# A change to a kernel

A Trainium2 kernel in raw Bass. Each change is traced through the code before it is run; then its result is given, and at the end why.

## The inputs

From the reference program:

~~~python
kernel_name = 'mk_pixart_seq_d1_seqx_r2_338e10'
~~~

The reference program's inputs, by name, type and shape:

~~~text
x: float32 [1, 4096, 512]
ctx_1024: float32 [1, 3202, 512]
cond_1024: float32 [1, 512]
L0_xcond_Wq: float32 [512, 512]
L0_xcond_bq: float32 [512]
L0_xcond_Wkv: float32 [512, 1024]
L0_xcond_bkv: float32 [1024]
L0_xcond_Wp: float32 [512, 512]
L0_xcond_bp: float32 [512]
L0_xcond_Wss_q: float32 [512, 1024]
L0_xcond_bss_q: float32 [1024]
L0_xcond_Wss_kv: float32 [512, 1024]
L0_xcond_bss_kv: float32 [1024]
~~~

## The kernel

This version passes the check below. Parts that the changes do not touch are left out, as marked.

~~~python
from contextlib import ExitStack
import concourse.bass as bass
from concourse import mybir
P = 128
F32 = mybir.dt.float32
I32 = mybir.dt.int32
ALU = mybir.AluOpType
ACT = mybir.ActivationFunctionType
AX_X = mybir.AxisListType.X
AX_XY = mybir.AxisListType.XY
RMAX = bass.bass_isa.ReduceOp.max
ds = bass.ds
# ... lines 13 to 16 left out
def cross_attention(nc, x, ctx, cond, Wq, bq, Wkv, bkv, Wp, bp, Wss_q, bss_q, Wss_kv, bss_kv, out):
    _, LQ, H = x.shape
    LKV = ctx.shape[1]
    DH = H // NH
    FT = H // P
    HG = P // DH
    NG = NH // HG
    QB = 512
    HB = QB // 2
    NB = LQ // QB
    TPB = QB // P
    NT = LKV // P
    TAIL = LKV - NT * P
    CT = 5
    NC = NT // CT
    KB = -(-LKV // QB)
    RING = 3
    PR = 5
    ADDS = NT - 1
    UNITS = NG * NB
    SCALE = float(DH) ** -0.5
    LT = P + TAIL
    assert DH == 32 and HG == 4 and NG == 4 and TAIL * HG <= 32 and NT % PR == 0 and NT % CT == 0
    assert LKV - (KB - 1) * QB == LT and KB == NB - 1 and KB % 2 == 1 and NT == 25
# ... lines 41 to 58 left out
    def rows_of(h):
        return slice(h * DH, (h + 1) * DH)
    def halves_of(half):
        return slice(half * HB, (half + 1) * HB)
    def attention():
        with ExitStack() as st:
            def sb(name, shape, dt=F32):
                return st.enter_context(nc.sbuf_tensor(name, shape, dt))
            def sem(name):
                return st.enter_context(nc.semaphore(name))
# ... lines 69 to 74 left out
            ks = sb("ks", [P, NT * P])
            vg = sb("vg", [P, NT, P])
# ... lines 77 to 86 left out
            ones = sb("ones", [P, DH])
# ... lines 88 to 99 left out
            s_max = sb("s_max", [P, NG])
            g_max = sb("g_max", [P, NG])
            shift = sb("shift", [P, NG])
            shift_t = sb("shift_t", [P, 1])
            p_tail = sb("p_tail", [P, QB])
            l_sb = sb("l_sb", [P, QB])
            r_sb = sb("r_sb", [P, QB])
            l_blk = sb("l_blk", [P, QB * NH // P])
            l_t = sb("l_t", [P, 2, QB * NH // P])
            l_a = sb("l_a", [P, QB * NH // P])
            l_c = sb("l_c", [P, QB * NH // P])
            r_blk = sb("r_blk", [P, QB * NH // P])
            l_tops = sb("l_tops", [P, 2, NB + 1])
            l_top = sb("l_top", [P, 2])
            l_ok = sb("l_ok", [P, 3])
            o_all = sb("o_all", [P, NG, QB])
            arena = sb("arena", [P, 14 * W])
            def part(i):
# ... lines 118 to 125 stand in the diff
            y_sb = part(11).rearrange("p (j f) -> p j f", j=TPB)
            wkv = arena[:, 0:2 * W].rearrange("p (t n) -> p t n", t=FT)
            wss_kv = arena[:, 2 * W:4 * W].rearrange("p (t n) -> p t n", t=FT)
            wss_q = arena[:, 4 * W:6 * W].rearrange("p (t n) -> p t n", t=FT)
            ct = [part(6 + i).rearrange("p (t q) -> p t q", t=FT) for i in range(2)]
            cin = [part(8 + i).rearrange("p (j f) -> p j f", j=TPB) for i in range(2)]
            k_st = [part(10 + i).rearrange("p (t q) -> p t q", t=FT) for i in range(2)]
            v_st = [part(12 + i).rearrange("p (j f) -> p j f", j=TPB) for i in range(2)]
            bank = st.enter_context(nc.psum_tensor("bank", [P, 8, 512], F32))
            consts = sem("consts")
            fills = sem("fills")
            cond_in = sem("cond_in")
            bss_in = sem("bss_in")
            bp_in = sem("bp_in")
            bias_in = sem("bias_in")
            wss_in = [sem(f"wss_in{i}") for i in range(2)]
            wkv_in = [sem(f"wkv_in{i}") for i in range(2)]
            wq_in = sem("wq_in")
# ... lines 144 to 163 left out
            v_out = [sem(f"v_out{i}") for i in range(2)]
# ... lines 165 to 167 left out
            e_done = sem("e_done")
            pv_done = sem("pv_done")
            p_added = sem("p_added")
            job_done = sem("job_done")
            job_taken = sem("job_taken")
# ... lines 173 to 189 left out
            SEQ = [("c", 0), ("c", 1), ("x", 0)] + [("c", c) for c in range(2, KB)]
# ... lines 191 to 204 left out
            V_JOBS = 2 + 2 + TPB * (KB - 1) + 2
            OUT_CUTS = (0, 176, 344, QB)
            def schedule():
# ... lines 208 to 221 left out
                            if b > 0:
                                jobs.extend(("y", b - 1, 0, i) for i in range(2))
                        else:
                            if b > 0:
                                jobs.append(("y", b - 1, g, 0))
                            jobs.append(("l", u - 1))
                            if b > 0:
                                jobs.extend(("y", b - 1, g, i) for i in (1, 2))
                            if b + 1 < NB:
                                jobs.extend(("q", b + 1, g - 1, i) for i in range(2))
                        jobs.append(("o", u))
                jobs.append(("l", UNITS - 1))
                return {job: n for n, job in enumerate(jobs)}
            JOB = schedule()
            def o_bank(u):
                return 6 + u % 2
            def side_bank(u):
# ... lines 239 to 248 stand in the diff
                return slice(i * HB, (i + 1) * HB) if j == 0 else slice(OUT_CUTS[i], OUT_CUTS[i + 1])
            def y_last(b, j):
                return JOB["y", b, j, 1 if j == 0 else 2]
            x_items = 2 * NT + 1
            x_kt = kt[:, 0, 0:HG * TAIL]
            x_vt = vt[0:TAIL * HG, 0, :]
            x_qs = [qs[:, i, :] for i in range(2)]
            x_tail = [p_tail[0:TAIL * HG, :], qs[0:TAIL * HG, 2, :]]
            x_o = o_all[:, 0, :]
            x_blk = ones_blk[0:TAIL * HG, :, :]
            x_zero = shift[:, 0:1]
            m_row = r_sb
            row_tail = kt[:, 1, 0:HG * TAIL]
            row1 = bv_b[:, 0:P]
            m_part = ss_row[:, 0, 0:3 * HG * TPB].rearrange("p (a b) -> p a b", b=3)
            m_col = ss_row[:, 1, 0:HG * TPB]
            l_all = bss_b[:, :, :].rearrange("p a b -> p (a b)")
            r_all = xt[:, 0, :]
            x_ring, x_ops, x_lps = bank[:, 0:2 * RING, :], bank[:, 6, :], bank[:, 7, :]
            e_o = [part(i).rearrange("p (g q) -> p g q", g=NG) for i in (0, 1)]
            e_r = [part(i).rearrange("p (g q) -> p g q", g=NG) for i in (2, 3)]
            e_on = [part(i).rearrange("p (g q) -> p g q", g=NG) for i in (4, 5)]
            e_x = [part(i).rearrange("p (j f) -> p j f", j=TPB) for i in (6, 7)]
            e_y = [part(i).rearrange("p (j f) -> p j f", j=TPB) for i in (8, 9)]
# ... lines 273 to 304 left out
            class Unit:
                def __init__(self, G, half, par):
                    self.G, self.par = G, par
                    self.b = 2 * half + par
                    self.u = G * NB + self.b
                    self.use = G * (NB // 2) + half
            def scores_done(U, n):
                return U.u * x_items + n + 1
            def units(eng):
                with eng.Fori(0, NG) as g:
                    with eng.Fori(0, NB // 2) as half:
                        for par in range(2):
                            yield g, Unit(g, half, par)
# ... lines 318 to 321 left out
            def exact_sync(sp):
# ... lines 323 to 325 left out
                def load_keys(g):
# ... lines 327 to 332 left out
                    for h in range(HG):
                        sp.dma_start(x_kt[rows_of(h), h * TAIL:(h + 1) * TAIL],
                                     k_dram[ds(g * P + h * DH, DH), NT * P:LKV]).then_inc(x_tail_in, 16)
                        sp.dma_start(x_vt[TAIL * h:TAIL * (h + 1), h * DH:(h + 1) * DH],
                                     v_dram[NT * P:LKV, ds(g * P + h * DH, DH)]).then_inc(x_tail_in, 16)
# ... lines 338 to 344 left out
                with sp.Fori(0, NG) as g:
                    load_keys(g)
                    with sp.Fori(0, NB // 2) as half:
                        for par in range(2):
                            U = Unit(g, half, par)
# ... lines 350 to 352 left out
                sp.wait_ge(x_o_out, START + 16 * UNITS)
                sp.wait_ge(x_l_out, START + 16 * UNITS)
# ... lines 355 to 358 left out
                for i, par, b in exact_blocks(sp):
# ... lines 360 to 362 left out
                    for j in range(HG):
                        src = r_dram[:, cols].rearrange("(g j) q -> j g q", j=HG)[j:j + 1, :, :]
                        sp.dma_start(e_r[par][rows_of(j), :, :], src.broadcast_to([DH, NG, QB])).then_inc(x_or_in[par], 16)
# ... lines 366 to 390 left out
            def exact_tensor(pe):
                def scores(U, t, first=False):
                    if not first:
                        pe.wait_ge(x_e_done, U.u * x_items + 2 * t - 1)
                    for h in range(HG):
                        n, i = divmod(2 * t * 2 + h, 2)
                        mm = nc.tensor.matmul(x_ring[:, 2 * (n % RING) + i, :], ks[rows_of(h), t * P:(t + 1) * P],
                                              x_qs[U.par][rows_of(h), :], start=True, stop=False)
                    for h in range(HG):
                        n, i = divmod(2 * t * 2 + h, 2)
                        mm = nc.tensor.matmul(x_ring[:, 2 * (n % RING) + i, :], row1[rows_of(h), :],
                                              m_row[rows_of(h), :], start=False, stop=True)
# ... lines 403 to 410 left out
                def weigh(U, t):
                    pe.wait_ge(x_e_done, scores_done(U, 2 * t + 1))
                    if t == 0:
                        pe.wait_ge(x_o_taken, START + U.u)
                    for h in range(HG):
                        mm = nc.tensor.matmul(x_ops[rows_of(h), :], vg[:, t, rows_of(h)], pt[t % PR][:, h, :],
                                              start=(t == 0), stop=False, skip_group_check=True)
                    mm.then_inc(x_pv_done, 1)
                def weigh_tail(U):
                    pe.wait_ge(x_e_done, scores_done(U, x_items - 1))
                    nc.tensor.matmul(x_ops[:, :], x_vt, x_tail[U.par], start=False, stop=True,
                                     skip_group_check=True).then_inc(x_o_ready, 1)
                def denominators(U):
                    pe.wait_ge(x_l_taken, START + U.u)
                    pe.wait_ge(x_p_added, START + ADDS * (U.u + 1))
                    for h in range(HG):
                        nc.tensor.matmul(x_lps[rows_of(h), :], ones[:, :], acc[U.par][:, h, :],
                                         start=True, stop=False, skip_group_check=True)
                    nc.tensor.matmul(x_lps[:, :], x_blk.rearrange("p h d -> p (h d)"), x_tail[U.par], start=False, stop=True,
                                     skip_group_check=True).then_inc(x_l_ready, 1)
                def row_maxima(U):
# ... lines 432 to 436 left out
                    chunks = [slice(c * 512, min((c + 1) * 512, NT * P)) for c in range((NT * P + 511) // 512)]
                    for hs in range(HG * TPB):
                        h, sub = divmod(hs, TPB)
                        rows = rows_of(h)
                        q = x_qs[U.par][rows, sub * P:(sub + 1) * P]
                        for part in range(3):
                            pe.wait_ge(x_rows_taken, START + 3 * (HG * TPB * v + hs) + part - 2)
                            if part < 2:
                                for c in range(3 * part, 3 * part + 3):
# ... lines 446 to 460 left out
                for g, U in units(pe):
                    row_maxima(U)
                    scores(U, 0, True)
                    for t in range(NT):
                        if t < NT - 1:
# ... lines 466 to 468 left out
                        weigh(U, t)
                    weigh_tail(U)
                    denominators(U)
                for i, par, b in exact_blocks(pe):
                    pe.wait_ge(x_on_ready, START + b + 1)
                    for j in range(TPB):
                        pe.wait_ge(x_y_ready, START + TPB * (b - 2) + j + 1)
                        for g in range(NG):
                            mm = nc.tensor.matmul(bank[:, TPB * par + j, :], e_on[par][:, g, j * P:(j + 1) * P],
                                                  wp[:, g, :], start=(g == 0), stop=(g == NG - 1))
                        mm.then_inc(x_y_done, 1)
            def exact_scalar(act):
                act.wait_ge(x_consts, 4 + 2 * HG)
                for g, U in units(act):
                    for t in range(NT):
                        act.wait_ge(x_pv_done, START + NT * U.u + t - PR + 1)
                        if t < PR:
                            act.wait_ge(x_p_added, START + ADDS * (U.u - 1) + add_of(t + NT - PR))
                        else:
                            act.wait_ge(x_p_added, START + ADDS * U.u + add_of(t - PR))
                        for pair in range(2):
# ... lines 490 to 492 left out
                            nc.scalar.activation(pt[t % PR][:, 2 * pair:2 * pair + 2, :], x_ring[:, first:first + 2, :],
# ... lines 494 to 510 left out
            def exact_vector(dve):
                def row_maxima(U):
                    v = U.u
                    for hs in range(HG * TPB):
                        for part in range(3):
                            dve.wait_ge(x_rows_ready, 3 * (HG * TPB * v + hs) + part + 1)
                            src = x_ops[:, 0:P + TAIL] if part == 2 else \
                                x_ring[:, 3 * part:3 * part + 3, :].rearrange("p b n -> p (b n)")
                            nc.vector.reduce_max(m_part[:, hs, part:part + 1], src, AX_X).then_inc(x_rows_taken, 1)
# ... lines 520 to 527 left out
                for g, U in units(dve):
                    row_maxima(U)
                    sums = (acc[U.par], acc2)
                    for t in [1] + list(range(3, NT)):
                        k = add_of(t)
# ... lines 533 to 535 left out
                        elif k == 2:
                            dve.wait_ge(x_p_added, START + ADDS * U.u)
                        else:
                            dve.wait_ge(x_p_added, START + ADDS * U.u + k - 2)
                        a = sums[(k - 1) % 2]
                        nc.vector.tensor_tensor(a[:, :, :], (pt[t - 1] if k <= 2 else a)[:, :, :],
                                                pt[t % PR][:, :, :], ALU.add).then_inc(x_p_added, 1)
                    dve.wait_ge(x_p_added, START + ADDS * U.u + ADDS - 1)
                    nc.vector.tensor_tensor(sums[0][:, :, :], sums[0][:, :, :], acc2[:, :, :],
                                            ALU.add).then_inc(x_p_added, 1)
# ... lines 546 to 551 left out
                def add_residual(i, par, b):
                    dve.wait_ge(x_res_in[par], 16 * (i + 1))
                    dve.wait_ge(x_y_out[par], START + 16 * i)
                    nc.vector.tensor_tensor(e_x[par], e_x[par], bp_b[:, :].unsqueeze(1).broadcast_to([P, TPB, H]),
                                            ALU.add).then_inc(x_biased, 1)
                    dve.wait_ge(x_biased, b + 1)
                    for j in range(TPB):
                        dve.wait_ge(x_y_done, START + TPB * b + j + 1)
                        nc.vector.tensor_tensor(e_y[par][:, j, :], bank[:, TPB * par + j, :], e_x[par][:, j, :],
                                                ALU.add).then_inc(x_y_ready, 1)
# ... lines 562 to 570 left out
            with nc.Block() as block:
                @block.sync
                def _(sp):
                    def load_ctx(c):
                        if c >= 2:
                            sp.wait_ge(t_ready, FT * (seq_of(c - 2) + 1))
                        full = 1 if c == KB - 1 else TPB
                        sp.dma_start(cin[c % 2][:, 0:full, :], ctx2[c * QB:c * QB + full * P, :]
                                     .rearrange("(j p) f -> p j f", p=P)).then_inc(c_in[c % 2], 16)
                        if c == KB - 1:
                            sp.dma_start(cin[c % 2][0:TAIL, 1, :], ctx2[NT * P:LKV, :]).then_inc(c_in[c % 2], 16)
# ... lines 582 to 588 left out
                    def store_k(c):
                        n = QB if c < KB - 1 else LT
# ... lines 591 to 593 left out
                    def store_v(c):
                        full = TPB if c < KB - 1 else 1
                        sp.wait_ge(v_taken, v_before(seq_of(c)) + (TPB if c < KB - 1 else 2))
                        sp.dma_start(v_dram[c * QB:c * QB + full * P, :].rearrange("(j p) f -> p j f", p=P),
                                     v_st[c % 2][:, 0:full, :]).then_inc(v_out[c % 2], 16)
                        if c == KB - 1:
                            for q in range(HG):
                                sp.dma_start(v_dram[NT * P:LKV, q * P:(q + 1) * P],
                                             v_st[c % 2][q * DH:q * DH + TAIL, 1, q * P:(q + 1) * P]
                                             ).then_inc(v_out[c % 2], 16)
                    def load_kv(u, c):
                        if u > 0:
                            sp.wait_ge(pv_done, NT * (u - 1) + CT * (c + 1))
# ... lines 607 to 611 left out
                    def stored(c):
                        for par in range(2):
                            n = (c + 2 - par) // 2
                            sp.wait_ge(k_out[par], 16 * n)
                            sp.wait_ge(v_out[par], 16 * (n + (HG if c == KB - 1 and par == c % 2 else 0)))
# ... lines 617 to 651 left out
                    def load_r(b, heads):
# ... lines 653 to 656 left out
                        for h in range(HG):
                            src = r_dram[0:heads, b * QB:(b + 1) * QB].rearrange("(g j) q -> j g q", j=HG)[h:h + 1, :, :]
                            sp.dma_start(r_b[rows_of(h), 0:groups, :],
# ... lines 660 to 675 left out
                    for half in range(2):
                        sp.dma_start(wkv[:, :, half * H:(half + 1) * H],
                                     Wkv[:, half * H:(half + 1) * H].rearrange("(t p) n -> p t n", p=P)
                                     ).then_inc(wkv_in[half], 16)
# ... lines 680 to 694 left out
                    for c in range(2, KB):
                        if c + 2 < KB:
# ... lines 697 to 711 left out
                    stored(KB - 1)
                    load_kv(0, 4)
                    sp.wait_ge(consts, 5)
                    for g in range(NG):
                        for h in range(HG):
                            row = g * DH + h * TAIL
                            sp.dma_start(vt[row:row + TAIL, g, rows_of(h)],
                                         v_dram[NT * P:LKV, g * P + h * DH:g * P + (h + 1) * DH]).then_inc(vt_in, 16)
                    for b in range(NB):
                        for g in range(NG):
                            u = NG * b + g
                            more = u + 1 < UNITS
# ... lines 724 to 801 left out
                def _(pe):
                    def modulation_rows(w, n):
# ... lines 804 to 807 left out
                        for k in range(FT):
                            for c in range(HG):
                                mm = nc.tensor.matmul(bank[rows_of(c), 5 + 2 * (n % 2), 0:HB], silu_w[:, k, :],
                                                      src[:, k, c * HB:(c + 1) * HB], start=(k == 0), stop=(k == FT - 1))
                        mm.then_inc(v_done, 1)
                    def modulation_columns(w, n):
                        pe.wait_ge(v_taken, n)
                        for i in range(2):
                            mm = nc.tensor.matmul(bank[:, 5 + 2 * (n % 2), i:2 * FT:2], ss_row[:, w, i * P:(i + 1) * P],
                                                  ident[:, 0:P:DH], start=True, stop=True)
                        mm.then_inc(v_done, 1)
                    def transposes(s):
# ... lines 820 to 822 left out
                        for f in range(FT):
                            if s > 0:
                                pe.wait_ge(xt_ready, FT * (s - 1) + f + 1)
                            for j in range(TPB if c < KB - 1 else 2):
                                mm = nc.tensor.transpose(bank[:, f, j * P:(j + 1) * P], src[:, j, f * P:(f + 1) * P],
                                                         ident[:, :])
                            mm.then_inc(t_ready, 1)
                    def keys_or_queries(s, m):
# ... lines 831 to 834 left out
                        width = LT if kind == "c" and c == KB - 1 else QB
# ... lines 836 to 842 left out
                        for k in range(FT):
                            if m == 0:
                                pe.wait_ge(xt_ready, FT * s + k + 1)
                            mm = nc.tensor.matmul(bank[:, 4 + 2 * (n % 2), 0:width], w[:, k, m * P:(m + 1) * P],
                                                  src[:, k, 0:width], start=(k == 0), stop=(k == FT - 1))
                        mm.then_inc(kq_done, 1)
                    def values(s, j):
# ... lines 850 to 854 left out
                        for k in range(FT):
                            mm = nc.tensor.matmul(bank[:, 5 + 2 * (n % 2), :], ct[c % 2][:, k, j * P:(j + 1) * P],
                                                  wkv[:, k, H:2 * H], start=(k == 0), stop=(k == FT - 1))
                        mm.then_inc(v_done, 1)
                    def value_tail(s):
# ... lines 860 to 862 left out
                        for k in range(FT):
                            for q in range(HG):
                                mm = nc.tensor.matmul(bank[q * DH:q * DH + TAIL, 5 + 2 * (n % 2), 0:P],
                                                      ct[c % 2][:, k, P:LT], wkv[:, k, H + q * P:H + (q + 1) * P],
                                                      start=(k == 0), stop=(k == FT - 1), skip_group_check=True)
                        mm.then_inc(v_done, 1)
                    def sample():
                        pe.wait_ge(xt_ready, FT * (SAMPLE_AFTER + 2))
                        pe.wait_ge(kq_taken, kq_before(SAMPLE_AFTER) + FT)
                        for m in range(NG):
                            for h in range(HG):
                                mm = nc.tensor.matmul(bank[:, h, m * P:(m + 1) * P], k_st[0][rows_of(h), m, 0:P],
                                                      qs[rows_of(h), m, 0:P], start=True, stop=True)
# ... lines 876 to 881 left out
                    for s in range(N_SEQ):
                        kind, c = SEQ[s]
                        for i in range(FT):
# ... lines 885 to 887 left out
                            if kind == "c" and (c < KB - 1 or i == 0):
                                values(s, i)
                            if kind == "c" and c == KB - 1 and i == 1:
# ... lines 891 to 899 left out
                    def scores(u, t):
# ... lines 901 to 911 left out
                        for pair in range(2):
# ... lines 913 to 915 left out
                            for side in range(2):
                                out = slice(side * P // 2, (side + 1) * P // 2)
                                keys = slice(t * P + side * P // 2, t * P + (side + 1) * P // 2)
                                for h in (2 * pair, 2 * pair + 1):
                                    mm = nc.tensor.matmul(bank[out, 2 * (i % RING) + h % 2, :], ks[rows_of(h), keys],
                                                          qs[rows_of(h), g, :], start=True, stop=True)
                            mm.then_inc(s_ready, 1)
                    def weigh(u, t):
                        pe.wait_ge(e_done, items(u) + 2 * t + 2)
                        if t == 0 and u == 0:
                            pe.wait_ge(kq_taken, KQ_JOBS)
                        if t == 0 and u > 0:
                            pe.wait_ge(job_taken, JOB["o", u - 1])
                        for h in range(HG):
                            mm = nc.tensor.matmul(bank[rows_of(h), o_bank(u), :], vg[:, t, rows_of(h)],
                                                  pt[t % PR][:, h, :], start=(t == 0), stop=False, skip_group_check=True)
                        mm.then_inc(pv_done, 1)
                    def weigh_tail(u, half):
                        b, g = divmod(u, NG)
                        cols = halves_of(half)
                        pe.wait_ge(job_taken, JOB["p", b] + 1)
                        if u == 0:
                            pe.wait_ge(vt_in, 16 * NH)
                        for h in range(HG):
                            mm = nc.tensor.matmul(bank[rows_of(h), o_bank(u), cols], vt[:, g, rows_of(h)],
                                                  p_tail[:, cols], start=False, stop=True, skip_group_check=True)
                        if half == 1:
                            mm.then_inc(job_done, 1)
                    def free(job):
                        if JOB[job] > 0:
                            pe.wait_ge(job_taken, JOB[job])
                        else:
                            pe.wait_ge(v_taken, V_JOBS)
                    def project_queries(u, b, m, half, k):
                        job = ("q", b, m, half)
                        if k == 0:
                            free(job)
                        for c in range(HG):
                            col = m * P + c * DH
                            mm = nc.tensor.matmul(bank[rows_of(c), side_bank(u), halves_of(half)], wq[:, k, col:col + DH],
                                                  xt[:, k, halves_of(half)], start=(k == 0), stop=(k == FT - 1),
                                                  skip_group_check=True)
                        if k == FT - 1:
                            mm.then_inc(job_done, 1)
# ... lines 960 to 972 stand in the diff
                        free(("x", b, f))
                        if f == 0:
                            pe.wait_ge(x_ready, b)
                        for j in range(TPB):
                            mm = nc.tensor.transpose(bank[:, side_bank(u), j * P:(j + 1) * P],
                                                     xin[:, j, f * P:(f + 1) * P], ident[:, :])
                        mm.then_inc(job_done, 1)
                    def tail_scores(u, b):
                        free(("p", b))
                        if b == 0:
                            pe.wait_ge(kt_ready, HG)
                        for g in range(NG):
                            mm = nc.tensor.matmul(bank[rows_of(g), side_bank(u), :], kt[:, g, :], qs[:, g, :],
                                                  start=True, stop=True, skip_group_check=True)
                        mm.then_inc(job_done, 1)
                    def output(u, b, j, i, k):
                        job = ("y", b, j, i)
# ... lines 990 to 995 left out
                        for c in range(HG):
                            row = j * P + c * DH
                            mm = nc.tensor.matmul(bank[rows_of(c), side_bank(u), cols], on[:, k, row:row + DH],
                                                  wp[:, k, cols], start=(k == 0), stop=(k == NG - 1),
                                                  skip_group_check=True)
                        if k == NG - 1:
                            mm.then_inc(job_done, 1)
                    def first_side(u, b, t):
                        if b > 0:
                            if t < 4:
                                project_queries(u, b, 3, 0, t)
                            if 4 <= t < 6:
                                denominators(u, u - 1, t - 4)
                            if 6 <= t < 10:
                                project_queries(u, b, 3, 1, t - 6)
                            if 16 <= t < 20:
                                output(u, b - 1, 0, 0, t - 16)
                            if 20 <= t < 24:
                                output(u, b - 1, 0, 1, t - 20)
                        if b + 1 < NB and t in (10, 12, 13, 14):
                            turn_queries(u, b + 1, max(t - 11, 0))
                        if t == 11:
                            tail_scores(u, b)
                        if t in (15, 24):
                            weigh_tail(u, t // 24)
                    def later_side(u, b, g, t):
                        if b > 0:
                            if t < 4:
                                output(u, b - 1, g, 0, t)
                            if 6 <= t < 10:
                                output(u, b - 1, g, 1, t - 6)
                            if 10 <= t < 14:
                                output(u, b - 1, g, 2, t - 10)
                        if 4 <= t < 6:
                            denominators(u, u - 1, t - 4)
                        if b + 1 < NB:
                            if 14 <= t < 18:
                                project_queries(u, b + 1, g - 1, 0, t - 14)
                            if 18 <= t < 22:
                                project_queries(u, b + 1, g - 1, 1, t - 18)
                        if t in (22, 24):
                            weigh_tail(u, t // 24)
                    pe.wait_ge(fills, 1)
                    scores(0, 0)
                    for u in range(UNITS):
                        b, g = divmod(u, NG)
                        for t in range(NT):
                            if t + 1 < NT:
# ... lines 1044 to 1054 stand in the diff
                            mm = nc.tensor.matmul(bank[:, j, :], on[:, k, j * P:(j + 1) * P], wp[:, k, :],
                                                  start=(k == 0), stop=(k == NG - 1), skip_group_check=True)
                        if NG - 1 in groups:
                            mm.then_inc(part_done, 1)
                    pe.wait_ge(on_ready, last + 1)
# ... lines 1060 to 1066 stand in the diff
                                         start=True, stop=False, skip_group_check=True)
                    for h in range(HG):
                        mm = nc.tensor.matmul(bank[rows_of(h), side_bank(UNITS), :], ones_blk[:, h, :], p_tail[:, :],
                                              start=False, stop=True, skip_group_check=True)
                    mm.then_inc(job_done, 1)
                    for j in range(2, TPB):
                        last_output(j, range(NG - 1))
                    pe.wait_ge(on_ready, last + 2)
                    for j in range(TPB):
                        last_output(j, [NG - 1])
                    pe.wait_ge(range_step, 3)
                    pe.wait_ge(job_taken, JOB["l", UNITS - 1] + 1)
                    nc.tensor.matmul(bank[0:1, 7, 0:1], l_ok[:, 2:3], ones[:, 0:1], start=True, stop=True
                                     ).then_inc(flag_sum, 1)
                    with again(pe):
                        exact_tensor(pe)
                @block.scalar
                def _(act):
                    act.wait_ge(cond_in, 16)
                    nc.scalar.activation(silu_e[:, :], cond_c[:, :], ACT.Exp, scale=-1.0).then_inc(silu_step, 1)
                    for w, bias in ((1, bss_kv), (0, bss_q)):
                        for c in range(HG):
                            act.dma_start(bss_b[rows_of(c), w, :],
# ... lines 1090 to 1097 left out
                    def modulate(s):
# ... lines 1099 to 1101 left out
                        width = QB if c < KB - 1 else 2 * P
                        if s == 0 or kind == "x":
                            act.wait_ge(v_taken, 2 if w == 1 else v_before(1))
                        for f in range(FT):
                            act.wait_ge(t_ready, FT * s + f + 1)
                            nc.scalar.activation(dst[:, f, 0:width], bank[:, f, 0:width], ACT.Identity,
                                                 scale=mod[:, w, f:f + 1],
                                                 bias=mod[:, w, FT + f:FT + f + 1]).then_inc(xt_ready, 1)
                    def take_keys_or_queries(s, m):
                        kind, c = SEQ[s]
                        n = kq_before(s) + m
                        width = LT if kind == "c" and c == KB - 1 else QB
# ... lines 1114 to 1122 left out
                        nc.scalar.activation(dst, bank[:, 4 + 2 * (n % 2), 0:width], ACT.Identity,
# ... lines 1124 to 1128 left out
                            if i == 1 and s + 1 < N_SEQ:
                                modulate(s + 1)
                        if s == 5:
                            act.wait_ge(group_max, 1)
                            nc.scalar.activation(shift[:, :], g_max[:, :], ACT.Copy, scale=-SCALE).then_inc(shift_ready, 1)
                            act.wait_ge(consts, 7)
                            for g in range(NG):
                                rows = slice(g * DH, g * DH + HG * TAIL)
                                nc.scalar.activation(shift_t[rows, :], g_max[rows, g:g + 1], ACT.Copy,
                                                     scale=-SCALE).then_inc(shift_ready, 1)
                    act.wait_ge(kq_taken, KQ_JOBS)
                    for h in range(HG):
                        nc.scalar.activation(kt[rows_of(h), :, h * TAIL:(h + 1) * TAIL],
                                             k_st[(KB - 1) % 2][rows_of(h), :, P:LT], ACT.Copy).then_inc(kt_ready, 1)
                    act.wait_ge(shift_ready, 1 + NG)
                    def weights(u, t):
                        b, g = divmod(u, NG)
# ... lines 1146 to 1154 stand in the diff
                            act.wait_ge(s_ready, n + 1)
                            nc.scalar.activation(pt[t % PR][:, 2 * pair:2 * pair + 2, :], bank[:, first:first + 2, :],
                                                 ACT.Exp, scale=SCALE, bias=shift[:, g:g + 1]).then_inc(e_done, 1)
                    def finished(job):
                        act.wait_ge(job_done, JOB[job] + 1)
                    def take_queries(u, b, m, half):
                        finished(("q", b, m, half))
                        act.wait_ge(q_out[m], 16 * b)
                        nc.scalar.activation(qs[:, m, halves_of(half)], bank[:, side_bank(u), halves_of(half)],
                                             ACT.Identity, bias=bq_c[:, m:m + 1]).then_inc(job_taken, 1)
                    def take_denominators(u, of):
                        finished(("l", of))
                        if of > 0:
                            act.wait_ge(l_out, 16 * of)
                        nc.scalar.activation(l_sb[:, :], bank[:, side_bank(u), :], ACT.Copy).then_inc(job_taken, 1)
                    def take_tail(u, b):
                        finished(("p", b))
                        if b > 0:
                            act.wait_ge(pt_out, 16 * NG * b)
                        nc.scalar.activation(p_tail[:, :], bank[:, side_bank(u), :], ACT.Exp, scale=SCALE,
                                             bias=shift_t[:, :]).then_inc(job_taken, 1)
                    def modulate_queries(u, b, f):
                        finished(("x", b, f))
                        nc.scalar.activation(xt[:, f, :], bank[:, side_bank(u), :], ACT.Identity,
                                             scale=mod[:, 0, f:f + 1], bias=mod[:, 0, FT + f:FT + f + 1]
                                             ).then_inc(job_taken, 1)
                    def take_output(u, b, j, i):
# ... lines 1182 to 1184 left out
                        nc.scalar.activation(y_sb[:, j, y_cols(j, i)], bank[:, side_bank(u), y_cols(j, i)], ACT.Copy
                                             ).then_inc(job_taken, 1)
                    def take_sums(u):
# ... lines 1188 to 1191 left out
                        nc.scalar.activation(o_all[:, g, :], bank[:, o_bank(u), :], ACT.Copy).then_inc(job_taken, 1)
                    for u in range(UNITS):
                        b, g = divmod(u, NG)
                        for t in range(NT):
# ... lines 1196 to 1228 left out
                    take_sums(UNITS - 1)
                    take_denominators(UNITS, UNITS - 1)
# ... lines 1231 to 1233 left out
                def _(dve):
                    nc.vector.memset(ones[:, :], 1.0).then_inc(fills, 1)
# ... lines 1236 to 1259 left out
                    def prepare(s):
                        kind, c = SEQ[s]
                        src = xin if kind == "x" else cin[c % 2]
                        tiles = range(TPB) if kind == "x" or c < KB - 1 else range(2)
                        if kind == "x":
                            dve.wait_ge(x_in, 16)
                        else:
                            dve.wait_ge(c_in[c % 2], 16 * (c // 2 + 1) + (16 if c == KB - 1 else 0))
# ... lines 1268 to 1273 left out
                    def modulation_row(w, n):
                        dve.wait_ge(bss_in, 16 * 2 * HG)
                        dve.wait_ge(v_done, n + 1)
                        nc.vector.tensor_tensor(ss_row[:, w, :], bank[:, 5 + 2 * (n % 2), 0:HB], bss_b[:, w, :], ALU.add
                                                ).then_inc(v_taken, 1)
                    def modulation(w, n):
                        dve.wait_ge(v_done, n + 1)
                        src = bank[:, 5 + 2 * (n % 2), 0:2 * FT]
                        nc.vector.tensor_scalar_add(mod[:, w, 0:FT], src[:, 0:FT], 1.0)
                        nc.vector.tensor_copy(mod[:, w, FT:2 * FT], src[:, FT:2 * FT]).then_inc(v_taken, 1)
                    def take_values(s):
                        c = SEQ[s][1]
                        if c >= 2:
                            dve.wait_ge(v_out[c % 2], 16 * (c // 2))
                        for j in range(TPB if c < KB - 1 else 1):
                            n = v_before(s) + j
                            dve.wait_ge(v_done, n + 1)
                            nc.vector.tensor_tensor(v_st[c % 2][:, j, :], bank[:, 5 + 2 * (n % 2), :], bv_b[:, :],
                                                    ALU.add).then_inc(v_taken, 1)
                        if c == KB - 1:
                            n = v_before(s) + 1
                            dve.wait_ge(v_done, n + 1)
                            for q in range(HG):
                                rows, cols = slice(q * DH, q * DH + TAIL), slice(q * P, (q + 1) * P)
                                i = nc.vector.tensor_tensor(v_st[c % 2][rows, 1, cols], bank[rows, 5 + 2 * (n % 2), 0:P],
                                                            bv_b[rows, cols], ALU.add)
                            i.then_inc(v_taken, 1)
                    def sample_maxima():
                        dve.wait_ge(sample_done, 1)
                        for m in range(NG):
                            nc.vector.tensor_reduce(s_max[:, m:m + 1], bank[:, 0:HG, m * P:(m + 1) * P], op=ALU.max,
# ... lines 1305 to 1330 left out
                    def invert(b, heads):
# ... lines 1332 to 1335 left out
                        nc.vector.tensor_tensor(l_a[rows, :], l_blk[rows, :], l_t[rows, 0, :], ALU.add).then_inc(l_step, 1)
                        dve.wait_ge(l_step, 4 * b + 1)
                        nc.vector.tensor_tensor(l_c[rows, :], l_a[rows, :], l_t[rows, 1, :], ALU.add).then_inc(l_step, 1)
# ... lines 1339 to 1350 left out
                    def add_bias(b):
# ... lines 1352 to 1357 left out
                        nc.vector.tensor_tensor(rows[:, :, :], rows[:, :, :], bp_b[:, :].unsqueeze(1).broadcast_to([P, TPB, H]),
                                                ALU.add).then_inc(xy_ready, 1)
                    def add_residual(b, j):
                        dve.wait_ge(job_taken, y_last(b, j) + 1)
                        dve.wait_ge(xy_ready, b + 1)
                        nc.vector.tensor_tensor(y_sb[:, j, :], y_sb[:, j, :], xy[:, j, :], ALU.add).then_inc(y_added, 1)
# ... lines 1364 to 1371 left out
                    def later_side(b, g, t):
# ... lines 1373 to 1381 left out
                                if t == 17 + TPB:
                                    i.then_inc(stat_step, 1)
                            if t == 18 + TPB:
                                deviation(range(TPB), N_SEQ + 1 + b)
                        if b + 2 < NB and g == 2:
                            if t == 18:
                                dve.wait_ge(rstd_ready, N_SEQ + 2 + b)
                            if 18 <= t < 18 + TPB:
                                i = normalise(xin, t - 18)
                                if t == 17 + TPB:
                                    i.then_inc(x_ready, 1)
                        if b == NB - 1 and g == NG - 1:
                            if t == 10:
                                invert(b, NH - HG)
                            if t == 15:
                                divide(b, NG - 1)
                        if b == NB - 1 and g == 2 and t == 10:
# ... lines 1399 to 1416 stand in the diff
                            if g == 0:
# ... lines 1418 to 1427 stand in the diff
                    dve.wait_ge(r_done, NB + 1)
                    nc.vector.tensor_tensor(on[:, NG - 1, :], o_all[:, NG - 1, :], r_sb[:, :], ALU.mult
                                            ).then_inc(on_ready, 1)
                    dve.wait_ge(xy_ready, NB)
                    for j in range(TPB):
                        dve.wait_ge(y_out[j], 16 * (NB - 1))
                    rest = (NG - 1) * HG * P // NH
                    nc.vector.reduce_max(l_tops[:, 0, NB:NB + 1], l_sb[:, :], AX_X).then_inc(l_step, 1)
                    nc.vector.reduce_max(l_tops[:, 1, NB:NB + 1], r_sb[:, :], AX_X).then_inc(l_step, 1)
                    nc.vector.tensor_copy(l_tops[rest:P, :, last:last + 1], l_tops[rest:P, :, 0:1]).then_inc(l_step, 1)
                    dve.wait_ge(l_step, 4 * NB + 3)
                    nc.vector.tensor_reduce(l_top[:, :], l_tops[:, :, :], op=ALU.max, axis=AX_X).then_inc(range_step, 1)
                    dve.wait_ge(range_step, 1)
                    nc.vector.tensor_scalar(l_ok[:, 0:1], l_top[:, 0:1], SHIFT_OK_SUM, None, ALU.is_lt)
                    nc.vector.tensor_scalar(l_ok[:, 1:2], l_top[:, 1:2], SHIFT_OK_RECIP, None, ALU.is_lt
                                            ).then_inc(range_step, 1)
                    dve.wait_ge(range_step, 2)
                    nc.vector.tensor_tensor(l_ok[:, 2:3], l_ok[:, 0:1], l_ok[:, 1:2], ALU.mult).then_inc(range_step, 1)
                    for j in range(TPB):
                        dve.wait_ge(part_done, j + 1)
                        nc.vector.tensor_tensor(y_sb[:, j, :], bank[:, j, :], xin[:, j, :], ALU.add).then_inc(y_added, 1)
                    dve.wait_ge(flag_sum, 1)
                    nc.vector.tensor_scalar(flag[:, :], bank[0:1, 7, 0:1], P - 0.5, None, ALU.is_lt).then_inc(flag_ready, 1)
# ... lines 1451 to 1472 left out
~~~

## The check

Each version is built for the chip and then run in the instruction-level simulator with its race detector on. The run must end, and the outputs must be finite and agree with the reference within bounds. A version can fail by a data race, a semaphore race, a deadlock, NaN or inf, wrong values, a read of memory that it has not written, or a refusal by the build. The simulator fills memory that was never written with NaN and refuses most reads of bytes that still belong to an earlier tile. The race detector takes semaphore waits and drains, with what follows from them, as order. Queue order serves between TensorE's matmuls and transposes, except in the row-tile case below; on another engine it does not order a compute instruction's write after an earlier compute instruction's read, whatever the distance. It also counts as data races, when nothing orders them, two engines on one PSUM bank and 32-partition quadrant, reads included; two matmuls from different row tiles of one tiling mode into one bank and quadrant; and two Pool instructions in which different Q7 cores both read or both write the same 16 partitions, the cores being counted from each operand's start partition. A wait on an engine's compute instruction covers its earlier compute instructions. Most reads of SBUF or PSUM bytes last written under another tensor's name are refused, padding included.

## Change 1, to the kernel above

~~~diff
--- before.py
+++ after.py
@@ -118,8 +118,7 @@
                 return arena[:, i * W:(i + 1) * W]
             pt = [part(i).rearrange("p (h q) -> p h q", h=HG) for i in range(PR)]
             acc = [part(5 + i).rearrange("p (h q) -> p h q", h=HG) for i in range(2)]
-            odd = [part(i).rearrange("p (h q) -> p h q", h=HG) for i in (7, 12)]
-            acc2 = odd[0]
+            acc2 = part(7).rearrange("p (h q) -> p h q", h=HG)
             on = part(8).rearrange("p (g q) -> p g q", g=NG)
             r_b = part(9).rearrange("p (g q) -> p g q", g=NG)
             xy = part(10).rearrange("p (j f) -> p j f", j=TPB)
@@ -239,10 +238,6 @@
                 return 7 - u % 2
             def add_of(t):
                 return max(t - 1, 1) if t < 2 or t > 3 else 2
-            def apart(u):
-                return u < UNITS - 1
-            def added(u):
-                return sum(ADDS - apart(v) for v in range(u))
             def items(u):
                 return 2 * NT * u
             def y_cols(j, i):
@@ -960,13 +955,11 @@
                     def denominators(u, of, half):
                         if half == 0:
                             free(("l", of))
-                            pe.wait_ge(p_added, added(of + 1))
-                        sums = (acc[of % 2], odd[of % 2]) if apart(of) else (acc[of % 2],)
-                        for a in sums:
-                            for h in range(HG):
-                                mm = nc.tensor.matmul(bank[rows_of(h), side_bank(u), halves_of(half)], ones[:, :],
-                                                      a[:, h, halves_of(half)], start=(a is sums[0]), stop=(a is sums[-1]),
-                                                      skip_group_check=True)
+                            pe.wait_ge(p_added, ADDS * (of + 1))
+                        for h in range(HG):
+                            mm = nc.tensor.matmul(bank[rows_of(h), side_bank(u), halves_of(half)], ones[:, :],
+                                                  acc[of % 2][:, h, halves_of(half)], start=True, stop=True,
+                                                  skip_group_check=True)
                         if half == 1:
                             mm.then_inc(job_done, 1)
                     def turn_queries(u, b, f):
@@ -1044,11 +1037,11 @@
                                 scores(u, t + 1)
                             elif u + 1 < UNITS:
                                 scores(u + 1, 0)
-                            weigh(u, t)
                             if g == 0:
                                 first_side(u, b, t)
                             else:
                                 later_side(u, b, g, t)
+                            weigh(u, t)
                     last = NB - 1
                     def last_output(j, groups):
                         for k in groups:
@@ -1060,7 +1053,7 @@
                     for j in range(2):
                         last_output(j, range(NG - 1))
                     free(("l", UNITS - 1))
-                    pe.wait_ge(p_added, added(UNITS))
+                    pe.wait_ge(p_added, ADDS * UNITS)
                     pe.wait_ge(consts, 9)
                     for h in range(HG):
                         nc.tensor.matmul(bank[rows_of(h), side_bank(UNITS), :], ones[:, :], acc[(UNITS - 1) % 2][:, h, :],
@@ -1146,9 +1139,9 @@
                         if NT * u + t - PR >= 0:
                             act.wait_ge(pv_done, NT * u + t - PR + 1)
                             if t < PR:
-                                act.wait_ge(p_added, added(u - 1) + add_of(t + NT - PR))
+                                act.wait_ge(p_added, ADDS * (u - 1) + add_of(t + NT - PR))
                             else:
-                                act.wait_ge(p_added, added(u) + add_of(t - PR))
+                                act.wait_ge(p_added, ADDS * u + add_of(t - PR))
                         for pair in range(2):
                             n = items(u) + 2 * t + pair
                             first = 2 * (n % RING)
@@ -1399,18 +1392,16 @@
                             add_bias(b)
                     for u in range(UNITS):
                         b, g = divmod(u, NG)
-                        sums = (acc[u % 2], odd[u % 2])
+                        sums = (acc[u % 2], acc2)
                         for t in [1] + list(range(3, NT)):
                             k = add_of(t)
                             dve.wait_ge(e_done, items(u) + 2 * t + 2)
                             if k == 1 and u >= 2:
                                 dve.wait_ge(job_done, JOB["l", u - 2] + 1)
-                            if k == 2 and u == 1:
-                                dve.wait_ge(v_out[0], 16 * ((KB + 1) // 2 + HG))
-                            if k == 2 and u >= 2:
-                                dve.wait_ge(p_added, added(u - 1))
+                            if k == 2 and u > 0:
+                                dve.wait_ge(p_added, ADDS * u)
                             if k > 2:
-                                dve.wait_ge(p_added, added(u) + k - 2)
+                                dve.wait_ge(p_added, ADDS * u + k - 2)
                             a = sums[(k - 1) % 2]
                             nc.vector.tensor_tensor(a[:, :, :], (pt[t - 1] if k <= 2 else a)[:, :, :], pt[t % PR][:, :, :],
                                                     ALU.add).then_inc(p_added, 1)
@@ -1418,10 +1409,9 @@
                                 first_side(b, t)
                             else:
                                 later_side(b, g, t)
-                        if not apart(u):
-                            dve.wait_ge(p_added, added(u) + ADDS - 1)
-                            nc.vector.tensor_tensor(sums[0][:, :, :], sums[0][:, :, :], sums[1][:, :, :], ALU.add
-                                                    ).then_inc(p_added, 1)
+                        dve.wait_ge(p_added, ADDS * u + ADDS - 1)
+                        nc.vector.tensor_tensor(sums[0][:, :, :], sums[0][:, :, :], acc2[:, :, :], ALU.add
+                                                ).then_inc(p_added, 1)
                     last = NB - 1
                     dve.wait_ge(job_taken, JOB["l", UNITS - 1] + 1)
                     nc.vector.reciprocal(r_sb[:, :], l_sb[:, :]).then_inc(r_done, 1)
~~~

### Trace

1. Hunks in order.
 - Tiles: `odd` (arena parts 7 and 12) goes; `acc2` becomes part 7 alone.
 - Helpers: `apart` and `added` go.
 - PE `denominators`: `p_added` target becomes `ADDS * (of + 1)`; one matmul per head from `acc[of % 2]`, start and stop both True.
 - PE main loop: `weigh(u, t)` moves from before `first_side`/`later_side` to after. This touches `o_bank(u)`, `pv_done` and `job_done`.
 - PE epilogue: target `ADDS * UNITS`.
 - ACT `weights`: targets `ADDS * (u - 1) + ...` and `ADDS * u + ...`.
 - DVE sums: pair is `(acc[u % 2], acc2)`; the waits for k == 2 and k > 2 are changed, and the `v_out[0]` wait is removed.
 - DVE unit end: the final add runs in every unit.

2. Does each unit give exactly ADDS increments? NT = 25, so ADDS = 24. The list `[1] + list(range(3, NT))` has 1 + 22 = 23 entries, and the final add makes 24. `add_of(1)` = 1, `add_of(3)` = 2, `add_of(4)` = 3 and `add_of(24)` = 23 agree with it. Every target in the diff uses this scale.

3. Is `acc2` safe now that all units share it? In unit 0, k = 2 (t = 3) writes part 7 from `pt[2]` and `pt[3]`, the same bytes `odd[0]` named. In unit 1, k = 2 waits `p_added` >= 24, which is unit 0's final add, the last reader of `acc2`. For k = 3 the wait is 24u + 1, the add that wrote `acc[u % 2]`; at k = 23 it is 24u + 21. The final add waits 24u + 23. No other engine reads `acc2` here, so the chain is ordered.

4. Is `acc` safe against the PE? `denominators` for unit `of` waits 24(of + 1), which includes the final add. The next write of the same `acc` is in unit of + 2 at k = 1, and `dve.wait_ge(job_done, JOB["l", u - 2] + 1)` stands before it. The removed `v_out[0]` wait protected part 12 (`v_st[0]`), which the sums no longer write. The removed k == 2 wait on `added(u - 1)` is replaced by a stronger one.

5. Can the single-group denominator go wrong? Each head's matmul has its own rows and the chosen columns, start and stop True, into `side_bank(u)`. All of `acc` has been folded by then, and the operands are SBUF for both inputs. Legal and complete.

6. Can the move of `weigh` stall the PE? At t = 4, `denominators` waits for unit u-1's final add, which needs `e_done` through t = 24 of unit u-1, not any `weigh` of unit u. The `pv_done` wait of ACT's `weights(u, t)` reaches `weigh` only up to t - 5, so the half-step delay leaves slack there. The unprinted ACT placements keep this from being checked job by job, but no printed line closes a cycle.

7. Now the order inside the last step of a unit. At t = 24, `first_side` has `if t in (15, 24): weigh_tail(u, t // 24)` and `later_side` has `if t in (22, 24)`, so half = 1 is issued at t = 24 in every unit. Formerly `weigh(u, 24)` came before it; now the PE order is:
 - `scores(u + 1, 0)`;
 - `weigh_tail(u, 1)`, whose last matmul does `mm.then_inc(job_done, 1)`;
 - `weigh(u, 24)`, four matmuls with start False into `bank[rows_of(h), o_bank(u), :]`, incrementing `pv_done` to 25u + 25.
 The increment of `job_done` that stands for ("o", u) therefore precedes the last contribution to the bank. A wait on a compute instruction covers the engine's earlier compute instructions, and `weigh(u, 24)` is later.

8. Who reads that bank? `take_sums(u)` does `nc.scalar.activation(o_all[:, g, :], bank[:, o_bank(u), :], ACT.Copy)` and increments `job_taken`. Its waits (lines 1188 to 1191) and its place in ACT's loop are left out. Could another ACT wait order it after `weigh(u, 24)`? `weights(u + 1, t)` waits `pv_done` >= 25(u + 1) + t - 4: t = 0 gives 25u + 21, t = 1 gives 25u + 22, and only t = 4 gives 25u + 25, the increment of `weigh(u, 24)`.

9. Does `take_sums(u)` stand after `weights(u + 1, 4)`? Take u = 3, next unit 4 (b = 1, g = 0). At t = 0 the PE issues `scores(4, 1)` and reaches `project_queries(4, 1, 3, 0, 0)`, whose k == 0 runs `free(job)`: `pe.wait_ge(job_taken, JOB[job])`. In the printed part of `schedule`, `jobs.append(("o", u))` closes each unit, so this target includes ("o", 3); it must, since `side_bank(4)` = 7 = `o_bank(3)`. Until `take_sums(3)` completes, `scores(4, 2)`, issued at t = 1, cannot start, and `weights(4, 2)` has no `s_ready`. The passing code had the same block, so `take_sums(3)` must stand before `weights(4, 2)` on ACT. At that point only `weigh(3, 21)` is assured through the `weights` waits.

10. Does the reverse order hold, ACT's read before PE's write? `weigh(3, 24)` waits `e_done` >= items(3) + 50, the exponentials of its own chunk, and these come before `take_sums(3)` on ACT. Nothing in `weigh` for t > 0 waits `job_taken`. PE can write bank 7 on all four quadrants while ACT reads them. The Trainium skill's PSUM page makes two engines on one bank and quadrant a collision and says the hardware does not arbitrate.

11. The four missing lines could hold a `pv_done` wait. Formerly the `job_done` increment on `weigh_tail`, issued after `weigh(u, 24)`, covered the bank, so no such wait was needed. If the read does come early, `o_all` also misses 128 keys, but the unordered access is met first.

12. Ranking: the counters and the shared `acc2` hold. The fault is the moved `weigh`, which leaves the last accumulation of each unit after its own completion signal. The forecast is a data race on the PSUM bank `o_bank(u)`, between `weigh(u, 24)` and `take_sums(u)`; wrong values would be the consequence behind it. The remaining doubt is the unprinted waits of `take_sums`.

Verdict before the run: it fails with a data race (chance of passing: 5 in 100).

### Result

The version failed with a data race.

~~~text
PsumBankConflict: PSUM bank conflict (core 0): Activation READ(bank) and the earlier PE WRITE(bank) both use PSUM bank 6, partitions 0-31, and nothing orders them: the earlier instruction is PE instruction #749 and engine Activation is only synchronized with PE instructions through #748.
Prior Instruction I-2361 :  PE Matmult wait:S[e_done]>=50 out=[dt.float32@bank_set+3072:[[4096, 32], [1, 512]]] in=[dt.float32@arena_set+8192:[[28672, 128], [1, 512]], dt.float32@vg_set+3072:[[3200, 128], [1, 32]]] start_tensor_calc=False stop_tensor_calc=False tile_size=(128, 32) tile_position=(0, 0) 
Current Instruction I-19466 : ACT Activation wait:S[job_done]>=6 out=[dt.float32@o_all_set:[[2048, 128], [1, 512]]] in=[dt.float32@bank_set+3072:[[4096, 128], [1, 512]], 0, 1, 0] func=ActivationFunctionType.Copy  update:S[job_taken]++1
~~~

## Trying a fix

Step 7 found it. PE #749 is `weigh(0, 24)`: `e_done` >= 50, `vg` offset 3072 = 24 * 128, bank 6. Activation's `job_done` >= 6 is `JOB["o", 0]` + 1, reached by `weigh_tail(0, 1)`, #748. Only chunk 24 must precede that signal; other chunks may follow their side work.

~~~diff
--- before.py
+++ after.py
@@ -1038,9 +1038,12 @@
                             elif u + 1 < UNITS:
                                 scores(u + 1, 0)
+                            if t == NT - 1:
+                                weigh(u, t)
                             if g == 0:
                                 first_side(u, b, t)
                             else:
                                 later_side(u, b, g, t)
-                            weigh(u, t)
+                            if t < NT - 1:
+                                weigh(u, t)
                     last = NB - 1
                     def last_output(j, groups):
~~~

Each unit's last `weigh` again precedes the `job_done` of `weigh_tail(u, 1)`, so ACT's wait covers the whole accumulation. The count of `pv_done` is unchanged. Chunks 0 to 23 stay after the side work; ACT's `pv_done` wait reaches `weigh` only five chunks back, so no stall is expected. The run stopped at unit 0, so the shared `acc2` in later units and left-out waits remain the risk. Chance of passing: 88 in 100.

The patched version passed the check.

The run confirms that the patch cures the fault; it was not run on a chip. "Only chunk 24 must precede that signal" is false: all 25 chunks must, and chunks 0 to 23 already did, because their `weigh` calls are issued at earlier steps. The patch gives up the new order at t = 24 and keeps it elsewhere, with the shared `acc2`. Neither guard was tested alone.

## Why change 1 failed

The deciding rule comes from the check: a wait on an engine's compute instruction covers that instruction and its earlier compute instructions, so a wait on such an instruction's increment releases a bank by itself only if every write of the accumulation was issued before it. In the original kernel, `weigh(u, t)` stood before the side functions, so the tail's increment closed the accumulation.

On a chip, wrong results could follow if the two accesses overlap in time: the Trainium skill's PSUM page reports error 1004 and wrong data for such overlaps, and an early copy would also miss the last key tile.

The trace in hindsight. Step 7 decided it and holds. Step 8's counts are right for `pv_done`, but it passes over `act.wait_ge(s_ready, n + 1)`: the PE issues `scores(u + 1, 1)` after `weigh(u, 24)`, so the `s_ready` wait of `weights(u + 1, 1)` already covers that write. Step 9 is therefore false where it says that only `weigh(3, 21)` is assured: the `s_ready` wait of `weights(4, 0)` covers `weigh(3, 23)`, and that of `weights(4, 1)` covers `weigh(3, 24)`. A place before `weights(4, 2)` does not by itself prove the race; the read must stand before the `s_ready` waits of `weights(4, 1)`. For unit 0 the report, in which Activation is synchronized only through #748, shows that the read stood before those of `weights(1, 1)`. Step 9 also rested on unprinted ACT placements and part of `schedule`, step 11 on the unprinted waits of `take_sums`. For unit 0 the message settles the latter: the read carries no `pv_done` wait, and no other wait orders it. The worked case was unit 3 in bank 7; the report met the same pair earlier, in unit 0. Step 11's second consequence, the missing 128 keys, cannot arise in the patched version. Steps 2 to 5 concern lines that the patched version leaves unchanged, and its pass agrees with them.

To carry over. When a matmul of an accumulation group is moved on the PE queue, check that the compute instruction whose increment releases the PSUM bank is still issued after every write of that group, or that another wait of the reader covers the later writes, since of its engine's compute instructions a wait on a compute instruction covers by itself only that instruction and earlier ones.
